# A change to a kernel

A Trainium2 kernel in raw Bass. Each change is traced through the code before it is run; then its result is given, and at the end why.

## The inputs

From the reference program:

~~~python
kernel_name = 'mk_xattn_ffn_d1_seqx_r4_1f0990'
~~~

The reference program's inputs, by name, type and shape:

~~~text
x: float32 [16, 256, 512]
ctx_2048: float32 [16, 256, 512]
L0_xattn_Wq: float32 [512, 512]
L0_xattn_bq: float32 [512]
L0_xattn_Wk: float32 [512, 512]
L0_xattn_bk: float32 [512]
L0_xattn_Wv: float32 [512, 512]
L0_xattn_bv: float32 [512]
L0_xattn_Wo: float32 [512, 512]
L0_xattn_bo: float32 [512]
L0_ffn_gate_weight: float32 [8, 512]
L0_ffn_gate_up_weights: float32 [8, 704, 512]
L0_ffn_down_weights: float32 [8, 512, 352]
L0_ffn_shared_gate_up: float32 [1408, 512]
L0_ffn_shared_down: float32 [512, 704]
~~~

## The kernel

This version passes the check below. Parts that the changes do not touch are left out, as marked.

~~~python
from contextlib import ExitStack
import concourse.bass as bass
from concourse import mybir
F32 = mybir.dt.float32
F32R = mybir.dt.float32r
BF16 = mybir.dt.bfloat16
F16 = mybir.dt.float16
U32 = mybir.dt.uint32
I32 = mybir.dt.int32
ALU = mybir.AluOpType
ACT = mybir.ActivationFunctionType
X = mybir.AxisListType.X
P = 128
D = 512
KC = D // P
H, HD = 16, 32
T = 16 * 256
NT = T // P
SUB = 2
BT = SUB * P
NB = T // BT
# ... lines 22 to 26 left out
FS = 704
# ... lines 28 to 35 left out
FS_CH = [(i * P, min(P, FS - i * P)) for i in range((FS + P - 1) // P)]
# ... lines 37 to 42 left out
HI, LO = 0, 1
# ... lines 44 to 67 left out
def earlier_fills(step, i):
    mine = {name for name, bank in FULL_PASS if bank == BANK_OF[step]}
    if isinstance(i, int):
# ... lines 71 to 90 left out
def build(nc, x, ctx_t, wq_t, bq, wk_t, bk, wv_t, bv, wo_t, bo, wgate_t, wgu_t, wdn_t, wsgu_t, wsdn_t, out):
    with ExitStack() as whole:
# ... lines 93 to 96 left out
        z_d = dram("z_rows", [T, D], F32)
        zt_d = dram("z_columns", [NB, P, 2 * KC, BT], F16)
        x1_d = dram("x1_rows", [T, D], F32)
        base_d = dram("base_rows", [T, D], F32)
        y_d = dram("expert_rows", [SLOTS * P, D], F32)
        token_d = dram("slot_tokens", [SLOTS * P, 1], I32)
        def sb(name, shape, dt, stack=whole):
            return stack.enter_context(nc.sbuf_tensor(name, shape, dt))
# ... lines 105 to 110 left out
        tok_scores = sb("tok_scores", [P, NT, E], F32)
        ids_col = sb("ids_col", [P, SLOTS], I32)
        pos = sb("pos", [P, TOPK, NT], U32)
# ... lines 114 to 119 stand in the diff
        wv = sb("wv", [P, 2, KC, D], F32R, one)
        wo = sb("wo", [P, 2, KC, D], F32R, one)
        wgate = sb("wgate", [P, KC, E], F32, one)
        bias3 = sb("bias3", [P, 4 * D], BF16, one)
        ones3 = sb("ones3", [P, BT], BF16, one)
        onehot = sb("onehot", [GT, P], BF16, one)
# ... lines 126 to 137 stand in the diff
        v_p = sb("v_p", [P, SUB * NG, HD], F32, one)
        sc = sb("sc", [P, SUB, NG, H], F32, one)
        ex = sc
        pr = sb("pr", [P, SUB, NG, H], F32, one)
        row_max = sb("row_max", [P, SUB, NG], F32, one)
        row_sum = sb("row_sum", [P, SUB, NG], F32, one)
        row_inv = sb("row_inv", [P, SUB, NG], F32, one)
        spread = sb("spread", [P, SUB, NG, P], F32, one)
        spread_t = sb("spread_t", [P, SUB, NG * P], F32, one)
        at_t = xn_t
        x1 = sb("x1", [P, SUB, D], F32, one)
        z = sb("z", [P, SUB, D], F32, one)
        z_t = sb("z_t", [P, KC, BT], F32, one)
        z_parts = sb("z_parts", [P, 2, KC, BT], F16, one)
        logits_t = sb("logits_t", [E, BT], F32, one)
        stats = sb("stats", [P, 2 * SUB, 6], F32, one)
        mv = sb("mv", [P, 2 * SUB, 2], F32, one)
# ... lines 155 to 161 stand in the diff
        b_raw = [x1[0:3, 0, :], x1[0:3, 1, :], z[0:3, 0, :], z[0:3, 1, :]]
        b_rest = z_t[0:3, 0:2, :].rearrange("p c t -> p (c t)")
        b_part = [z_t[0:3, 2:4, :].rearrange("p c t -> p (c t)"), z_parts[0:3, 0].rearrange("p c t -> p (c t)").bitcast(F32)]
        b_bf = z_parts[0:3, 1, 0:2].rearrange("p c t -> p (c t)").bitcast(BF16)
        one.close()
        wsgu = sb("wsgu", [P, 2, KC, 2 * FS], F16)
        wsgu_place = ExitStack()
        wsgu_in = sb("wsgu_in", [P, KC, 2 * FS], F32, wsgu_place)
        wsgu_place.close()
        wsdn = sb("wsdn", [P, len(FS_CH), D], F32)
        two = ExitStack()
        wgu_place = ExitStack()
        wgu_in = sb("wgu_in", [P, E + 1, KC, 2 * F], F32, wgu_place)
# ... lines 175 to 182 stand in the diff
        three = ExitStack()
        gate_act = sb("gate_act", [P, GB, BT], F32, three)
        sh_t = sb("sh_t", [P, len(FS_CH), BT], F32, three)
# ... lines 186 to 211 left out
        three.close()
        four = ExitStack()
        zg = sb("zg", [P, 2, D], F32, four)
        zg_t = sb("zg_t", [P, 2, 2, D], F16, four)
        silu = sb("silu", [P, 2, F], F32, four)
        act_t = sb("act_t", [P, 2, 3 * P], F32, four)
        y_sb = sb("y_sb", [P, 2, D], F32, four)
        four.close()
        comb = [wgu_in[:, i].rearrange("p c n -> p (c n)")[:, 0:CB * D].rearrange("p (b d) -> p b d", b=CB) for i in range(4)]
        comb_out = comb[3]
        two.close()
        ident_ready = sem("ident_ready")
        const_ready = sem("const_ready")
        wk_loaded, wq_loaded, wv_loaded, wo_loaded, ws_loaded = (sem(f"{n}_loaded") for n in ("wk", "wq", "wv", "wo", "ws"))
        bias_loaded = sem("bias_loaded")
        bias_ready = sem("bias_ready")
        x_loaded = sem("x_loaded")
        res_loaded = sem("res_loaded")
        x1_stored = sem("x1_stored")
        zt_stored = sem("zt_stored")
        cx_loaded = sem("cx_loaded")
        wk_split, wq_split, wv_split, wo_split = (sem(f"{n}_split") for n in ("wk", "wq", "wv", "wo"))
        cx_split = sem("cx_split")
# ... lines 235 to 239 left out
        xn_ready = sem("xn_ready")
# ... lines 241 to 247 left out
        sh_loaded = [sem("sh_loaded0"), sem("sh_loaded1")]
# ... lines 249 to 253 left out
        dve_own = sem("dve_own")
# ... lines 255 to 261 left out
        def wait_drained(eng, step, block):
            eng.wait_ge(drained[BANK_OF[step]], earlier_fills(step, block) + 1)
# ... lines 264 to 283 left out
        wsdn_loaded = sem("wsdn_loaded")
        ws_rep_ready, ws_rep_turned = sem("ws_rep_ready"), sem("ws_rep_turned")
        ws_scaled = sem("ws_scaled")
        ws_high, ws_low = sem("ws_high"), sem("ws_low")
# ... lines 288 to 318 left out
        def rows(dram_ap, i):
            return dram_ap[bass.ds(i * BT, BT), :].rearrange("(s p) d -> p s d", p=P)
        @block.sync
        def _(sp):
            def load_x(i):
                sp.dma_start(x_sb[:, :, :], rows(x, i)).then_inc(x_loaded, 16)
            def load_res(i):
                sp.dma_start(x_res[:, :, :], rows(x, i)).then_inc(res_loaded, 16)
            def load_cx(i):
                sp.dma_start(cx_in[:, :, :], cx_v[:, :, bass.ds(i * BT, BT)]).then_inc(cx_loaded, 16)
            def load_w(w, src, done):
                sp.dma_start(w, src.rearrange("(c p) n -> p c n", p=P)).then_inc(done, 16)
            load_x(0)
            load_cx(0)
            load_w(wk_in, wk_t, wk_loaded)
            load_w(wq_in, wq_t, wq_loaded)
            load_w(wv_in, wv_t, wv_loaded)
            load_res(0)
            sp.wait_ge(xn_ready, SUB)
            load_x(1)
            load_w(wo_in, wo_t, wo_loaded)
            load_w(wgate[:, :, :], wgate_t, wo_loaded)
            sp.wait_ge(cx_split, 1)
            load_cx(1)
            sp.wait_ge(xn_ready, 2 * SUB)
            load_x(2)
            sp.wait_ge(cx_split, 2)
            load_cx(2)
            def store_columns(i):
                wait_drained(sp, "Z0", i)
# ... lines 349 to 351 left out
                sp.dma_start(zt_d[bass.ds(i - 1, 1)].rearrange("o p c t -> p (o c t)"), z_parts[:, :, :, :].rearrange("p h c t -> p (h c t)")).then_inc(zt_stored, 16)
            def body(i, behind, ahead, ahead2, ahead3):
                if behind:
                    store_columns(i)
                if ahead3:
                    sp.wait_ge(xn_ready, (i + 2) * SUB + SUB)
                    load_x(i + 3)
                if ahead3:
                    sp.wait_ge(cx_split, i + 3)
                    settle(sp)
                    load_cx(i + 3)
                wait_drained(sp, "O1", i)
                settle(sp)
                if ahead:
                    load_res(i + 1)
                sp.dma_start(rows(x1_d, i), x1[:, :, :]).then_inc(x1_stored, 16)
# ... lines 368 to 373 stand in the diff
            body(NB - 3, True, True, True, False)
# ... lines 375 to 389 stand in the diff
                sp.dma_start(rows(base_d, i), base[:, b, :, :]).then_inc(base_stored[b], 16)
                if more:
# ... lines 392 to 403 stand in the diff
            sp.dma_start(token_d.rearrange("(j p) o -> j (p o)", p=P), zero_id[:, :]).then_inc(zero_stored, 16)
            converted = CONVERT_FROM + E // 2
            with sp.Fori(0, converted // 2) as k:
# ... lines 407 to 413 left out
            with sp.Fori(0, SLOTS // 2) as k:
                for b in range(2):
# ... lines 416 to 418 left out
                    sp.dma_start(y_d[bass.ds(j * P, P), :], y_sb[:, b, :]).then_inc(y_stored[b], 16)
            def store_out(n, b):
                sp.wait_ge(c_done, n + 1)
                settle(sp)
                sp.dma_start(out[bass.ds(n * P, P), :], comb_out[:, b, :]).then_inc(out_stored[b], 16)
# ... lines 424 to 435 left out
        def _(pe):
            def mm(o, l, r, start, stop):
                return nc.tensor.matmul(o, l, r, start=start, stop=stop)
            PARTS = ((HI, HI), (HI, LO), (LO, HI))
            def project(name, w, src, part, i, chunks):
                for c in chunks:
# ... lines 442 to 444 left out
                    oc = bank_ap(step)[:, c % 2 * BT:(c % 2 + 1) * BT]
                    for kc in range(KC):
                        for wp, sp_ in PARTS:
                            mm(oc, w[:, wp, kc, c * P:(c + 1) * P], src[:, sp_, kc, :],
                               kc == 0 and (wp, sp_) == PARTS[0], False)
                    if isinstance(i, int) and i < 0 and c == 0:
                        pe.wait_ge(bias_ready, {"K": 1, "Q": 2, "V": 3}[name])
                    last = mm(oc, bias3[:, part * D + c * P:part * D + (c + 1) * P], ones3[:, :], False, True)
                    if c % 2 == 1:
                        last.then_inc(full[BANK_OF[step]], 1)
            def turn_x(i):
                for s in range(SUB):
                    step = f"X{s}"
                    wait_free(pe, step, i)
                    pe.wait_ge(xn_ready, (i + 1) * SUB + (s + 1))
# ... lines 460 to 462 left out
            def project_k(i, chunks):
                if chunks[0] == 0:
                    pe.wait_ge(cx_split, i + 2)
# ... lines 466 to 471 left out
            def turn_z(i):
                for s in range(SUB):
                    step = f"Z{s}"
                    wait_free(pe, step, i)
                    pe.wait_ge(z_ready, (i - 1) * SUB + (s + 1))
                    for kc in range(KC):
                        last = nc.tensor.transpose(bank_ap(step)[:, kc * P:(kc + 1) * P], z[:, s, kc * P:(kc + 1) * P], ident[:, :])
                    last.then_inc(full[BANK_OF[step]], 1)
            def route(i):
                wait_free(pe, "L", i)
                wait_drained(pe, "Z0", i)
                wait_drained(pe, "Z1", i)
                for kc in range(KC):
                    last = mm(bank_ap("L")[0:E, 0:BT], wgate[:, kc, :], z_t[:, kc, :], kc == 0, kc == KC - 1)
                last.then_inc(full[BANK_OF["L"]], 1)
            def turn_logits(i):
                wait_free(pe, "LT", i)
                settle(pe)
                for s in range(SUB):
                    last = nc.tensor.transpose(bank_ap("LT")[:, s * E:(s + 1) * E], logits_t[:, s * P:(s + 1) * P], ident[0:E, 0:E])
                last.then_inc(full[BANK_OF["LT"]], 1)
# ... lines 493 to 531 left out
            def project_out(s, i):
                step = f"O{s}"
                wait_free(pe, step, i)
                if isinstance(i, int) and i == NB - 1:
                    pe.wait_ge(ws_scaled, 1)
                pe.wait_ge(at_split, i * SUB + (s + 1))
                mm(bank_ap(step), ones3[:, 0:P], bias3[:, 3 * D:4 * D], True, False)
                for kc in range(KC):
                    for ap, wp in PARTS:
                        last = mm(bank_ap(step), at_t[:, ap, kc, s * P:(s + 1) * P], wo[:, wp, kc, :],
                                  False, kc == KC - 1 and (ap, wp) == PARTS[-1])
# ... lines 543 to 549 stand in the diff
                scores(0, i, (0,))
                for n in range(SUB * NU):
                    if n + 1 < SUB * NU:
                        scores((n + 1) // NU, i, ((n + 1) % NU,))
                    if ahead:
                        (project_k if n < KC else project_q)(i, (n % KC,))
                transpose_weights(0, i)
                if ahead:
# ... lines 558 to 563 stand in the diff
                if isinstance(i, int) and i == NB - 1:
                    wait_free(pe, "O1", i)
                    pe.wait_ge(ws_rep_ready, 1)
                    nc.tensor.transpose(bank_ap("O1")[:, 0:P], ws_rep, ident[:, :]).then_inc(ws_rep_turned, 1)
                if behind:
                    route(i)
                attend(0, i)
                attend(1, i)
                if ahead:
                    project("V", wv, cx_t, 2, i, (2, 3))
                if behind:
                    turn_logits(i)
                if isinstance(i, int) and i == 0:
                    pe.wait_ge(wo_split, 1)
                    pe.wait_ge(bias_ready, 4)
                project_out(0, i)
                project_out(1, i)
# ... lines 581 to 587 left out
            project("V", wv, cx_t, 2, -1, range(KC))
            pe.wait_ge(const_ready, 1)
            pe.wait_ge(wo_loaded, 32)
# ... lines 591 to 600 stand in the diff
                if not (isinstance(i, int) and i == 0):
                    pe.wait_ge(sh_out, (i - 1) * SH_STEPS + (step + 1))
            def gate_up(i, b, fs):
                for f in fs:
                    f0, fn = FS_CH[f]
                    sh_free(i, f)
                    for half in range(2):
                        for kc in range(KC):
                            for wp, zp in PARTS:
                                last = mm(sh_bank(f)[0:fn, half * BT:(half + 1) * BT], wsgu[:, wp, kc, half * FS + f0:half * FS + f0 + fn],
                                          zt_in[:, b, zp, kc, :], kc == 0 and (wp, zp) == PARTS[0], kc == KC - 1 and (wp, zp) == PARTS[-1])
                    last.then_inc(sh_full, 1)
            def down(i, b):
                n = len(FS_CH)
                for fs in (range(n - 1), range(n - 1, n)):
                    for s in range(SUB):
                        if fs[0] == 0:
                            sh_free(i, n + s)
                        for f in fs:
# ... lines 620 to 622 left out
                            last = mm(sh_bank(n + s), sh_t[0:fn, f, s * P:(s + 1) * P], wsdn[0:fn, f, :], f == 0, f == n - 1)
                        if fs[0] == n - 1:
                            last.then_inc(sh_full, 1)
            def shared(i, b, k):
# ... lines 627 to 639 stand in the diff
            mm(psum_b[3][:, 0:NT * E], upper[:, :], flat, True, True)
            mm(psum_b[3][:, NT * E:2 * NT * E], ones_b[:, :], flat, True, True).then_inc(r_rank, 1)
            gate_up(0, 0, range(4, 6))
            pe.wait_ge(r_ranked, 1)
            pe.wait_ge(wsdn_loaded, 32)
# ... lines 645 to 647 left out
            pe.wait_ge(sh_loaded[0], 2 * 32 + 32)
            gate_up(4, 0, range(4))
# ... lines 650 to 652 left out
            gate_up(4, 0, range(4, 6))
# ... lines 654 to 663 left out
            def turn_rows(j, b, k):
                pe.wait_ge(g_loaded[b], k * 16 + 16)
                if not (isinstance(j, int) and j == 0):
                    pe.wait_ge(t_out, j)
                for kc in range(KC):
                    last = nc.tensor.transpose(t_bank[:, kc * P:(kc + 1) * P], zg[:, b, kc * P:(kc + 1) * P], ident[:, :])
                last.then_inc(t_full, 1)
            def open_expert(j, b):
                e = pe.value_load(slot_expert[0:1, bass.ds(j, 1)], min_val=0, max_val=E - 1)
                pe.wait_ge(t_out, j + 1)
                if not (isinstance(j, int) and j < 2):
                    pe.wait_ge(g_out, j - 1)
                for kc in range(KC):
                    for zp, wp in PARTS:
                        for half in range(2):
                            last = mm(g_bank(b, half), zg_t[:, b, zp, kc * P:(kc + 1) * P],
                                      wgu[:, bass.ds(e * UNIT + ((wp * KC + kc) * 2 + half) * F, F)],
                                      kc == 0 and (zp, wp) == PARTS[0], kc == KC - 1 and (zp, wp) == PARTS[-1])
                last.then_inc(g_full, 1)
                return e
            def turn_act(j, b):
                pe.wait_ge(g_out, j + 1)
                if not (isinstance(j, int) and j == 0):
# ... lines 687 to 690 left out
            def close_expert(j, b):
                e = pe.value_load(slot_expert[0:1, bass.ds(j, 1)], min_val=0, max_val=E - 1)
                pe.wait_ge(a_out, j + 1)
                if not (isinstance(j, int) and j == 0):
# ... lines 695 to 732 left out
        def _(act):
            def copy(o, i_):
                return nc.scalar.activation(o, i_, ACT.Copy)
# ... lines 736 to 740 left out
            def z_out(i):
                if not (isinstance(i, int) and i == 1):
                    act.wait_ge(zt_stored, (i - 1) * 16)
                for s in range(SUB):
# ... lines 745 to 747 left out
                    nc.scalar.activation(z_parts[:, HI, :, s * P:(s + 1) * P], turned, ACT.Copy, scale=2.0 ** Z_EXP).then_inc(zt_high, 1)
            def x_out(i):
                for s in range(SUB):
                    wait_full(act, f"X{s}", i)
                    copy(xn_t[:, HI, :, s * P:(s + 1) * P], bank_ap(f"X{s}").rearrange("p (c t) -> p c t", c=KC)).then_inc(xt_high, 1)
# ... lines 753 to 758 stand in the diff
            def weights_out(s, i):
                for u in range(NU):
                    step = f"T{s}{u}"
                    wait_full(act, step, i)
                    copy(spread_t[:, s, u * BANK:(u + 1) * BANK], bank_ap(step)).then_inc(drained[BANK_OF[step]], 1)
            def body(i, behind, ahead):
                if ahead:
                    x_out(i)
                for s in range(SUB):
                    act.wait_ge(shifted, i * SUB + (s + 1))
                    nc.scalar.activation(ex[:, s], sc[:, s], ACT.Exp).then_inc(exp_ready, 1)
                if ahead:
                    wait_full(act, "S13", i)
                    projected(i, "K0", k_t, 0)
                    projected(i, "K1", k_t, 1)
                weights_out(0, i)
                if behind:
                    z_out(i)
# ... lines 777 to 782 stand in the diff
                sums_out(copy, 1)
                if ahead:
                    projected(i, "V1", v_t, 1)
            for part, b in enumerate((bq, bk, bv, bo)):
                act.dma_start(b_raw[part], b.partition_broadcast(3)).then_inc(bias_loaded, 16)
            def weights_high(w, w_in, loaded, count):
                act.wait_ge(loaded, count)
                copy(w[:, HI], w_in).then_inc(w_high, 1)
# ... lines 791 to 796 left out
            weights_high(wo, wo_in, wo_loaded, 32)
            projected(-1, "V1", v_t, 1)
            body(0, False, True)
# ... lines 800 to 808 stand in the diff
            def sh_bank(step):
                return psum_a[:, step * BANK:(step + 1) * BANK] if step < 4 else psum_b[step - 4][:, :]
            def gate(i, f):
# ... lines 812 to 815 left out
                nc.scalar.activation(gate_act[0:fn, f % GB, :], sh_bank(f)[0:fn, 0:BT], ACT.Silu, scale=ws_scale[0:fn, 3:4]).then_inc(silu_ready, 1)
# ... lines 817 to 819 left out
            def weights_high16(i, f):
                e, c = half_of(i, f)
                act.wait_ge(w_low16, e * 2 + 1)
                act.activation(wgu[:, bass.ds(e * UNIT + c * 2 * F, 4 * F)], wgu_in[:, bass.ds(e + 1, 1), c:c + 2, :].rearrange("p o c n -> p (o c n)"),
                               ACT.Copy, scale=w_scale[:, 2:3]).then_inc(w_high16, 1)
# ... lines 825 to 833 left out
            def rows_high(j, b):
                act.wait_ge(t_full, j + 1)
                nc.scalar.activation(zg_t[:, b, HI, :], psum_b[0][:, :], ACT.Copy, scale=2.0 ** Z_EXP).then_inc(zg_high, 1)
            def step(j, b, k):
                act.wait_ge(g_full, j + 1)
                nc.scalar.activation(silu[:, b, :], psum_a[:, 2 * b * BANK:2 * b * BANK + F], ACT.Silu, scale=w_scale[:, 3:4]).then_inc(g_silu, 1)
                if not (isinstance(j, int) and j == SLOTS - 1):
                    rows_high(j + 1, 1 - b)
                if not (isinstance(j, int) and j == 0):
# ... lines 843 to 846 left out
            def rows_out(j, b, k):
                act.wait_ge(d_full, j + 1)
                if not (isinstance(j, int) and j < 2):
# ... lines 850 to 881 left out
        def _(dve):
# ... lines 883 to 885 left out
            def split_bias(part):
                raw = b_raw[part]
                link(V.tensor_copy(b_bf, raw))
                link(V.tensor_copy(b_part[0], b_bf))
                link(V.tensor_tensor(b_rest, raw, b_part[0], ALU.subtract))
                link(V.tensor_copy(b_bf, b_rest))
                link(V.tensor_copy(b_part[1], b_bf))
                link(V.tensor_tensor(b_rest, b_rest, b_part[1], ALU.subtract))
                link(V.tensor_scalar(raw, b_part[0], ident[0:3, 0:1], None, ALU.mult))
                link(V.scalar_tensor_tensor(out=b_part[1], in0=b_part[1], scalar=ident[0:3, 1:2], in1=raw, op0=ALU.mult, op1=ALU.add))
                link(V.scalar_tensor_tensor(out=raw, in0=b_rest, scalar=ident[0:3, 2:3], in1=b_part[1], op0=ALU.mult, op1=ALU.add))
                V.tensor_copy(bias3[0:3, part * D:(part + 1) * D], raw).then_inc(bias_ready, 1)
            def x_stats(i):
                dve.wait_ge(x_loaded, i * 16 + 16)
                for s in range(SUB):
                    mark(V.bn_stats(stats[:, s, :], x_sb[:, s, :]))
# ... lines 902 to 905 left out
            def normalise_x(i):
                for s in range(SUB):
                    dve.wait_ge(rstd_ready, stat_no(i, 0, s))
                    V.tensor_scalar(xn[:, s, :], x_sb[:, s, :], mv[:, s, 0:1], rstd[:, s:s + 1], ALU.subtract, ALU.mult).then_inc(xn_ready, 1)
# ... lines 910 to 921 left out
            def shift(i, s):
# ... lines 923 to 925 left out
                V.tensor_tensor(sc[:, s], sc[:, s], row_max[:, s, :].unsqueeze(2).broadcast_to([P, NG, H]), ALU.subtract).then_inc(shifted, 1)
            def softmax(i, s):
# ... lines 928 to 930 left out
                V.tensor_tensor(pr[:, s], ex[:, s], row_inv[:, s, :].unsqueeze(2).broadcast_to([P, NG, H]), ALU.mult).then_inc(pr_ready, 1)
            def find_scale(scale, turned):
                power, up, down = (scale[:, n:n + 1].bitcast(U32) for n in (1, 2, 3))
                link(V.tensor_reduce(out=scale[:, 0:1], in_=turned, axis=X, op=ALU.max))
                link(V.tensor_scalar(power, scale[:, 0:1].bitcast(U32), EXPONENT, None, ALU.bitwise_and))
                link(V.tensor_scalar(power, power, float(SMALLEST << 23), None, ALU.max))
                mark(V.tensor_scalar(up, power, -1.0, float((2 * 127 + W_EXP) << 23), ALU.mult, ALU.add))
                link(V.tensor_scalar(down, power, float((W_EXP + Z_EXP) << 23), None, ALU.subtract))
            def z_low(i):
                for s in range(SUB):
                    dve.wait_ge(zt_high, (i - 1) * SUB + (s + 1))
                    V.scalar_tensor_tensor(out=z_parts[:, LO, :, s * P:(s + 1) * P], in0=bank_ap(f"Z{s}").rearrange("p (c t) -> p c t", c=KC),
                                           scalar=2.0 ** Z_EXP, in1=z_parts[:, HI, :, s * P:(s + 1) * P],
                                           op0=ALU.mult, op1=ALU.subtract).then_inc(drained[BANK_OF[f"Z{s}"]], 1)
            def logits_out(i):
                wait_full(dve, "L", i)
                V.tensor_copy(logits_t[:, :], bank_ap("L")[0:E, 0:BT]).then_inc(drained[BANK_OF["L"]], 1)
            def turned_logits_out(i):
                wait_full(dve, "LT", i)
                V.tensor_copy(tok_scores[:, bass.ds((i - 1) * SUB, SUB), :], bank_ap("LT")[:, 0:SUB * E].rearrange("p (s e) -> p s e", s=SUB)).then_inc(drained[BANK_OF["LT"]], 1)
# ... lines 951 to 956 stand in the diff
                own_scores(i, 0, range(NU))
                shift(i, 0)
# ... lines 959 to 963 left out
                shift(i, 1)
                if ahead2:
# ... lines 966 to 976 stand in the diff
                    dve.wait_ge(ws_loaded, 16)
                    link(V.tensor_reduce(out=ws_scale[:, 0:1], in_=wsgu_in[:, :, :].rearrange("p c n -> p (c n)"), axis=X, op=ALU.max, apply_absolute_value=True))
                    V.tensor_copy(ws_rep, ws_scale[:, 0:1].broadcast_to([P, P])).then_inc(ws_rep_ready, 1)
                    dve.wait_ge(ws_rep_turned, 1)
                    find_scale(ws_scale, bank_ap("O1")[:, 0:P])
                    dve.sem_inc(ws_scaled, 1)
                wait_full(dve, "VT1", i)
                if ahead:
                    projected(i, "V0", v_t, 0)
                if behind:
                    logits_out(i)
                wait_full(dve, "P0", i)
                if not (isinstance(i, int) and i == 0):
                    dve.wait_ge(x1_stored, i * 16)
                    dve.wait_ge(z_stored, i * 16)
                sums_out(V.tensor_copy, 0)
                for s in range(SUB):
                    hi, lo = (at_t[:, part, :, s * P:(s + 1) * P] for part in (HI, LO))
                    raw = at_raw[:, :, s * P:(s + 1) * P]
                    wait_drained(dve, f"P{s}", i)
                    link(V.tensor_copy(hi, raw))
                    low(V, lo, raw, hi).then_inc(at_split, 1)
# ... lines 999 to 1004 stand in the diff
                    wait_drained(dve, f"O{s}", i)
                    link(V.bn_stats(stats[:, SUB + s, :], x1[:, s, :]))
                    settle(dve)
                    V.bn_aggr(mv[:, SUB + s, :], stats[:, SUB + s, :]).then_inc(stat_ready, 1)
                for s in range(SUB):
                    dve.wait_ge(rstd_ready, stat_no(i, 1, s))
                    V.tensor_scalar(z[:, s, :], x1[:, s, :], mv[:, SUB + s, 0:1], rstd[:, SUB + s:SUB + s + 1], ALU.subtract, ALU.mult).then_inc(z_ready, 1)
            def x_low(i):
                for s in range(SUB):
                    dve.wait_ge(xt_high, (i + 1) * SUB + (s + 1))
                    low(V, xn_t[:, LO, :, s * P:(s + 1) * P], bank_ap(f"X{s}").rearrange("p (c t) -> p c t", c=KC),
                        xn_t[:, HI, :, s * P:(s + 1) * P]).then_inc(drained[BANK_OF[f"X{s}"]], 1)
# ... lines 1017 to 1019 left out
            low(V, wk[:, LO], wk_in, wk[:, HI]).then_inc(wk_split, 1)
            x_low(-1)
            dve.wait_ge(bias_loaded, 16 * 4)
# ... lines 1023 to 1032 stand in the diff
            body(0, False, True, True)
            DVE_SIGNALS = 12
            with dve.Fori(1, NB - 2) as i:
                own_.enter(i - 1, DVE_SIGNALS)
                body(i, True, True, True)
# ... lines 1038 to 1047 stand in the diff
            wait_drained(dve, "LT", NB)
            dve.wait_ge(z_stored, 16 * NB)
            dve.wait_ge(x1_stored, 16 * NB)
            dve.wait_ge(zt_stored, 16 * NB)
            link(V.tensor_reduce(out=d_m[:, :], in_=tok_scores[:, :, :], axis=X, op=ALU.max))
            V.tensor_tensor(d_s[:, :, :], tok_scores[:, :, :], d_m[:, :].unsqueeze(2).broadcast_to([P, NT, E]), ALU.subtract).then_inc(r_shift, 1)
# ... lines 1054 to 1058 left out
            link(V.tensor_tensor(d_s[:, :, :], d_s[:, :, :], d_m[:, :].unsqueeze(2).broadcast_to([P, NT, E]), ALU.mult))
# ... lines 1060 to 1075 left out
            for e in range(E):
                mark(V.tensor_tensor_scan(out=run[:, :, e], data0=ones_f[:, :], data1=tot[:, :, e], initial=0.0, op0=ALU.mult, op1=ALU.add))
# ... lines 1078 to 1081 left out
            link(V.tensor_tensor_scan(out=tiles_of[:, 1, :], data0=ones_f[:, 0:E], data1=tiles_of[:, 0, :], initial=0.0, op0=ALU.mult, op1=ALU.add))
            link(V.tensor_tensor(tiles_of[:, 2, :], tiles_of[:, 1, :], tiles_of[:, 0, :], ALU.subtract))
            link(V.tensor_scalar(tiles_of[:, 3, :], tiles_of[:, 2, :], float(P), None, ALU.mult))
# ... lines 1085 to 1089 left out
            link(V.tensor_tensor(rank[:, :, :], rank[:, :, :], tot[:, :, :], ALU.subtract))
            link(V.tensor_tensor(rank[:, :, :], rank[:, :, :], tiles_of[:, 3, :].unsqueeze(1).broadcast_to([P, NT, E]), ALU.add))
            for k in range(TOPK):
                link(V.tensor_tensor(picked[:, k], picked[:, k], rank[:, :, :], ALU.mult))
# ... lines 1094 to 1097 left out
            def gate_times_up(i, f):
                fn = FS_CH[f][1]
                dve.wait_ge(silu_ready, i * len(FS_CH) + (f + 1))
                V.scalar_tensor_tensor(out=sh_t[0:fn, f, :], in0=sh_bank(f)[0:fn, BT:2 * BT], scalar=ws_scale[0:fn, 3:4],
                                       in1=gate_act[0:fn, f % GB, :], op0=ALU.mult, op1=ALU.mult).then_inc(sh_out, 1)
            def add_shared(i, b):
                for s in range(SUB):
                    n = len(FS_CH) + s
                    dve.wait_ge(sh_full, i * SH_STEPS + (n + 1))
                    V.tensor_tensor(base[:, b, s, :], sh_bank(n), base[:, b, s, :], ALU.add).then_inc(sh_out, 1)
# ... lines 1108 to 1111 left out
            def weights_low16(i, f):
                e, c = (i - CONVERT_FROM) * 2 + f // 2, f % 2 * 2
                dve.wait_ge(w_high16, (i - CONVERT_FROM) * 4 + (f + 1))
                V.scalar_tensor_tensor(out=wgu[:, bass.ds(e * UNIT + (KC + c) * 2 * F, 4 * F)], in0=wgu_in[:, bass.ds(e + 1, 1), c:c + 2, :].rearrange("p o c n -> p (o c n)"),
                                       scalar=w_scale[:, 2:3], in1=wgu[:, bass.ds(e * UNIT + c * 2 * F, 4 * F)], op0=ALU.mult, op1=ALU.subtract).then_inc(w_low16, 1)
            def shared_block(i, b, k, after):
# ... lines 1118 to 1120 left out
                dve.wait_ge(sh_loaded[b], k * 32 + 32)
# ... lines 1122 to 1148 left out
            def index_out(j, b, k):
                if not (isinstance(j, int) and j < 2):
                    dve.wait_ge(g_loaded[b], k * 16)
                V.tensor_copy(gather_ix[:, b:b + 1], ids_col[:, bass.ds(j, 1)]).then_inc(g_ix, 1)
            def rows_low(j, b):
                dve.wait_ge(zg_high, j + 1)
                V.scalar_tensor_tensor(out=zg_t[:, b, LO, :], in0=t_bank[:, :], scalar=2.0 ** Z_EXP, in1=zg_t[:, b, HI, :],
                                       op0=ALU.mult, op1=ALU.subtract).then_inc(t_out, 1)
            def gated(j, b):
                dve.wait_ge(g_silu, j + 1)
                V.scalar_tensor_tensor(out=silu[:, b, :], in0=psum_a[:, (2 * b + 1) * BANK:(2 * b + 1) * BANK + F], scalar=w_scale[:, 3:4],
                                       in1=silu[:, b, :], op0=ALU.mult, op1=ALU.mult).then_inc(g_out, 1)
# ... lines 1161 to 1176 left out
            def combine(n, b, k):
# ... lines 1178 to 1183 left out
                V.scalar_tensor_tensor(out=comb_out[:, b, :], in0=comb[1][:, b, :], scalar=top_w[:, bass.ds(n, 1), 1],
                                       in1=comb[2][:, b, :], op0=ALU.mult, op1=ALU.add).then_inc(c_done, 1)
            n = 0
            for i, tiles in zip(range(SHARED_FIRST, NB), TAIL_TILES):
# ... lines 1188 to 1192 left out
                dve.wait_ge(sh_loaded[i % 2], (i // 2) * 32 + 32)
# ... lines 1194 to 1198 left out
        def _(pool):
# ... lines 1200 to 1211 left out
            G.affine_select(out=ident[:, :], in_=ident[:, :], compare_op=ALU.not_equal, fill=1.0, base=0,
# ... lines 1213 to 1215 left out
            def split_context(i):
                if not (isinstance(i, int) and i == 0):
                    wait_full(pool, "V1", i - 2)
# ... lines 1219 to 1221 left out
                link(G.tensor_copy(cx_t[:, HI], cx_in[:, :, :]))
                low(G, cx_t[:, LO], cx_in[:, :, :], cx_t[:, HI]).then_inc(cx_split, 1)
            split_context(0)
            def weights_low(n, w, w_in, done):
                pool.wait_ge(w_high, n)
                low(G, w[:, LO], w_in, w[:, HI]).then_inc(done, 1)
            weights_low(2, wq, wq_in, wq_split)
            weights_low(3, wv, wv_in, wv_split)
# ... lines 1230 to 1232 left out
            for tile, dims in ((onehot, [[1, P]]), (other, [[0, UG], [1, P]])):
                link(G.affine_select(out=tile[:], in_=tile[:], compare_op=ALU.is_ge, fill=0.0, base=0, pattern=dims, channel_multiplier=-H))
                link(G.affine_select(out=tile[:], in_=tile[:], compare_op=ALU.is_ge, fill=0.0, base=H - 1,
                                     pattern=[[-st, n] for st, n in dims], channel_multiplier=H))
# ... lines 1237 to 1243 stand in the diff
                        inverse_std(s, stat_no(i + 2, 0, s))
                for s in range(SUB):
                    pool.wait_ge(pr_ready, i * SUB + (s + 1))
                    for u in range(NU):
                        G.tensor_tensor(spread[:, s, u * UG:(u + 1) * UG, :].rearrange("p r (t g) -> p r t g", t=GT),
                                        pr[:, s, u * UG:(u + 1) * UG, :].unsqueeze(2).broadcast_to([P, UG, GT, H]),
                                        own[:, :].unsqueeze(1).unsqueeze(3).broadcast_to([P, UG, GT, H]), ALU.mult).then_inc(spread_ready, 1)
                if ahead2:
                    split_context(i + 2)
                for s in range(SUB):
                    inverse_std(SUB + s, stat_no(i, 1, s))
# ... lines 1255 to 1260 stand in the diff
                own_.enter(i - 1, POOL_SIGNALS)
                body(i, True)
            own_.leave(NB - 3)
            body(NB - 2, False)
            body(NB - 1, False)
            pool.wait_ge(x1_stored, 16 * NB)
            pool.wait_ge(z_stored, 16 * NB)
            pool.wait_ge(zt_stored, 16 * NB)
            wait_drained(pool, "LT", NB)
            mark(G.iota(iota_e[:, :], [[1, E]], base=0, channel_multiplier=0, allow_small_or_imprecise_dtypes=True))
            mark(G.iota(iota_slot[:, :], [[1, SLOTS]], base=0, channel_multiplier=0, allow_small_or_imprecise_dtypes=True))
            mark(G.iota(iota_rows[:, :], [[P, NT]], base=0, channel_multiplier=0, allow_small_or_imprecise_dtypes=True))
            mark(G.iota(tok_id[:, :], [[P, NT]], base=0, channel_multiplier=1))
# ... lines 1274 to 1276 left out
            G.affine_select(out=upper[:, :], in_=upper[:, :], compare_op=ALU.is_gt, fill=0.0, base=0,
# ... lines 1278 to 1280 left out
            def stage(n, b):
                link(G.tensor_copy(pos_ix[:, b, :], pos[:, :, bass.ds(n, 1)].rearrange("p k o -> p (k o)")))
            def scatter(n, b, k):
                if not (isinstance(k, int) and k == 0):
                    pool.wait_ge(ids_scattered[b], k * (16 * TOPK))
                mark(G.tensor_copy(tok_ix[:, b:b + 1], tok_id[:, bass.ds(n, 1)]))
                stage(n, b)
                settle(pool)
                for pick in range(TOPK):
                    pool.indirect_dma_start(out=token_d[:, :], out_offset=bass.IndirectOffsetOnAxis(ap=pos_ix[:, b, pick:pick + 1], axis=0),
# ... lines 1291 to 1301 left out
            def gather(j, b):
                pool.wait_ge(g_ix, j + 1)
                if not (isinstance(j, int) and j < 2):
                    pool.wait_ge(t_full, j - 1)
                settle(pool)
                pool.indirect_dma_start(out=zg[:, b, :], out_offset=None, in_=z_d[:, :],
                                        in_offset=bass.IndirectOffsetOnAxis(ap=gather_ix[:, b:b + 1], axis=0)).then_inc(g_loaded[b], 16)
# ... lines 1309 to 1315 left out
            def fetch(n, b):
# ... lines 1317 to 1320 left out
                for pick in range(TOPK):
                    pool.indirect_dma_start(out=comb[pick][:, b, :], out_offset=None, in_=y_d[:, :],
                                            in_offset=bass.IndirectOffsetOnAxis(ap=pos_ix[:, b, pick:pick + 1], axis=0)).then_inc(c_loaded[b], 16)
# ... lines 1324 to 1359 left out
~~~

## The check

Each version is built for the chip and then run in the instruction-level simulator with its race detector on. The run must end, and the outputs must be finite and agree with the reference within bounds. A version can fail by a data race, a semaphore race, a deadlock, NaN or inf, wrong values, a read of memory that it has not written, or a refusal by the build. The simulator fills memory that was never written with NaN and refuses most reads of bytes that still belong to an earlier tile.

## Change 1, to the kernel above

~~~diff
--- before.py
+++ after.py
@@ -114,6 +114,13 @@
         top_w = sb("top_w", [P, NT, 8], F32)
         slot_expert = sb("slot_expert", [P, SLOTS], I32)
         ws_scale, w_scale = sb("ws_scale", [P, 4], F32), sb("w_scale", [P, 4], F32)
+        early = ExitStack()
+        x_sb = sb("x_sb", [P, SUB, D], F32, early)
+        cx_in = sb("cx_in", [P, KC, BT], F32, early)
+        cx_t = sb("cx_t", [P, 2, KC, BT], F32R, early)
+        early.close()
+        zt_in = sb("zt_in", [P, 2, 2, KC, BT], F16)
+        base = sb("base", [P, 2, SUB, D], F32)
         one = ExitStack()
         wq = sb("wq", [P, 2, KC, D], F32R, one)
         wk = sb("wk", [P, 2, KC, D], F32R, one)
@@ -126,12 +133,9 @@
         other = sb("other", [GT, UG, P], BF16, one)
         own = sb("own", [P, GT], F32, one)
         neg_half = sb("neg_half", [P, 1], F32, one)
-        x_sb = sb("x_sb", [P, SUB, D], F32, one)
         x_res = sb("x_res", [P, SUB, D], F32, one)
         xn = sb("xn", [P, SUB, D], F32, one)
         xn_t = sb("xn_t", [P, 2, KC, BT], F32R, one)
-        cx_in = sb("cx_in", [P, KC, BT], F32, one)
-        cx_t = sb("cx_t", [P, 2, KC, BT], F32R, one)
         qv_t = sb("qv_t", [2 * HD, BT, H], F32, one)
         q_t, v_t = qv_t[0:HD], qv_t[HD:2 * HD]
         k_t = sb("k_t", [HD, BT, H], F32, one)
@@ -155,7 +159,7 @@
         var_eps = sb("var_eps", [P, 2 * SUB], F32, one)
         rstd = sb("rstd", [P, 2 * SUB], F32, one)
         at_raw = z[:, :, :].rearrange("p s (c t) -> p (s c) t", t=BT)
-        ws_rep = x_sb[:, 0, 0:P]
+        ws_rep = xn[:, 0, 0:P]
         w_in = ([spread[:, s].rearrange("p (c r) n -> p c (r n)", c=KC) for s in range(SUB)]
                 + [spread_t[:, s].rearrange("p (c n) -> p c n", c=KC) for s in range(SUB)])
         wk_in, wq_in, wv_in, wo_in = w_in
@@ -175,8 +179,6 @@
         wgu_place.close()
         wgu = sb("wgu", [P, E * UNIT], F16, two)
         wdn = sb("wdn", [P, len(F_CH), E * D], F32, two)
-        zt_in = sb("zt_in", [P, 2, 2, KC, BT], F16, two)
-        base = sb("base", [P, 2, SUB, D], F32, two)
         gather_ix = sb("gather_ix", [P, 2], I32, two)
         pos_ix = sb("pos_ix", [P, STAGES, TOPK], U32, two)
         tok_ix = sb("tok_ix", [P, STAGES], I32, two)
@@ -368,6 +370,9 @@
                 sp.wait_ge(z_ready, i * SUB + SUB)
                 settle(sp)
                 sp.dma_start(rows(z_d, i), z[:, :, :]).then_inc(z_stored, 16)
+            def load_block(i, b):
+                sp.dma_start(zt_in[:, b].rearrange("p h c t -> p (h c) t"), zt_d[bass.ds(i, 1)].rearrange("o p c t -> p (o c) t")).then_inc(sh_loaded[b], 16)
+                sp.dma_start(base[:, b, :, :], rows(x1_d, i)).then_inc(sh_loaded[b], 16)
             body(0, False, True, True, True)
             with sp.Fori(1, NB - 3) as i:
                 body(i, True, True, True, True)
@@ -375,15 +380,22 @@
             body(NB - 2, True, True, False, False)
             wait_full(sp, "V1", NB - 2)
             load_w(wsgu_in[:, :, :], wsgu_t, ws_loaded)
+            sp.wait_ge(cx_split, NB)
+            sp.wait_ge(xn_ready, NB * SUB)
+            sp.wait_ge(zt_stored, 16 * 2)
+            sp.wait_ge(x1_stored, 16 * 2)
+            load_block(0, 0)
+            load_block(1, 1)
             body(NB - 1, True, False, False, False)
+            sp.wait_ge(ws_low, KC)
+            whole_ch = FS // P
+            load_w(wsdn[:, 0:whole_ch, :], wsdn_t[0:whole_ch * P, :], wsdn_loaded)
+            sp.dma_start(wsdn[0:FS - whole_ch * P, whole_ch, :], wsdn_t[whole_ch * P:FS, :]).then_inc(wsdn_loaded, 16)
             store_columns(NB)
             sp.wait_ge(x1_stored, 16 * NB)
             sp.wait_ge(z_stored, 16 * NB)
             sp.wait_ge(zt_stored, 16 * NB)
             wait_drained(sp, "LT", NB)
-            def load_block(i, b):
-                sp.dma_start(zt_in[:, b].rearrange("p h c t -> p (h c) t"), zt_d[bass.ds(i, 1)].rearrange("o p c t -> p (o c) t")).then_inc(sh_loaded[b], 16)
-                sp.dma_start(base[:, b, :, :], rows(x1_d, i)).then_inc(sh_loaded[b], 16)
             def store_base(i, b, k, more):
                 sp.wait_ge(sh_out, i * SH_STEPS + SH_STEPS)
                 settle(sp)
@@ -392,12 +404,6 @@
                     sp.wait_ge(base_stored[b], k * 16 + 16)
                     settle(sp)
                     load_block(i + 2, b)
-            load_block(0, 0)
-            load_block(1, 1)
-            sp.wait_ge(ws_low, KC)
-            whole_ch = FS // P
-            load_w(wsdn[:, 0:whole_ch, :], wsdn_t[0:whole_ch * P, :], wsdn_loaded)
-            sp.dma_start(wsdn[0:FS - whole_ch * P, whole_ch, :], wsdn_t[whole_ch * P:FS, :]).then_inc(wsdn_loaded, 16)
             for e in range(E):
                 sp.dma_start(wgu_in[:, e + 1], wgu_t[:, e, :].rearrange("(c p) n -> p c n", p=P)).then_inc(wgu_loaded, 16)
             sp.wait_ge(const2_ready, 1)
@@ -543,7 +549,7 @@
                 last.then_inc(full[BANK_OF[step]], 1)
             def body(i, behind, ahead):
                 if isinstance(i, int) and i == 0:
-                    for step in ("Q0", "Q1", "V0", "V1"):
+                    for step in ("Q0", "Q1"):
                         wait_drained(pe, step, -1)
                 if ahead:
                     turn_x(i)
@@ -558,6 +564,9 @@
                     project("V", wv, cx_t, 2, i, (0, 1))
                 if behind:
                     turn_z(i)
+                if isinstance(i, int) and i == 0:
+                    for step in ("V0", "V1"):
+                        wait_drained(pe, step, -1)
                 v_pairs(0, i)
                 transpose_weights(1, i)
                 v_pairs(1, i)
@@ -591,10 +600,6 @@
             body(0, False, True)
             with pe.Fori(1, NB - 1) as i:
                 body(i, True, True)
-            body(NB - 1, True, False)
-            turn_z(NB)
-            route(NB)
-            turn_logits(NB)
             def sh_bank(step):
                 return psum_a[:, step * BANK:(step + 1) * BANK] if step < 4 else psum_b[step - 4][:, :]
             def sh_free(i, step):
@@ -627,13 +632,18 @@
                 pe.wait_ge(sh_loaded[b], k * 32 + 32)
                 gate_up(i, b, range(len(FS_CH)))
                 down(i, b)
-            for step in ("P0", "P1", "T12", "T13", "O0", "O1"):
+            body(NB - 1, True, False)
+            for step in ("P0", "P1", "T12", "T13"):
                 wait_drained(pe, step, NB - 1)
-            wait_drained(pe, "LT", NB)
-            wait_drained(pe, "Z0", NB)
             pe.wait_ge(ws_low, KC)
             pe.wait_ge(sh_loaded[0], 32)
-            gate_up(0, 0, range(4))
+            gate_up(0, 0, range(2))
+            turn_z(NB)
+            gate_up(0, 0, range(2, 4))
+            route(NB)
+            turn_logits(NB)
+            for step, i in (("O0", NB - 1), ("O1", NB - 1), ("LT", NB), ("Z0", NB)):
+                wait_drained(pe, step, i)
             pe.wait_ge(r_cnt, 1)
             pe.wait_ge(const2_ready, 1)
             flat = cnt_b[:, :, :].rearrange("p n e -> p (n e)")
@@ -753,6 +763,9 @@
             def projected(i, step, dst, b):
                 wait_full(act, step, i)
                 heads_out(step, dst, b)
+            def shared_high(kcs):
+                for kc in kcs:
+                    nc.scalar.activation(wsgu[:, HI, kc, :], wsgu_in[:, kc, :], ACT.Copy, scale=ws_scale[:, 2:3]).then_inc(ws_high, 1)
             def pairs_out(s, i):
                 wait_full(act, f"VT{s}", i)
                 copy(v_p[:, s * NG:(s + 1) * NG, :], bank_ap(f"VT{s}").rearrange("p (g d) -> p g d", d=HD)).then_inc(drained[BANK_OF[f"VT{s}"]], 1)
@@ -777,6 +790,9 @@
                 pairs_out(0, i)
                 weights_out(1, i)
                 pairs_out(1, i)
+                if isinstance(i, int) and i == NB - 1:
+                    act.wait_ge(ws_scaled, 1)
+                    shared_high((0, 1))
                 wait_full(act, "P1", i)
                 if not (isinstance(i, int) and i == 0):
                     act.wait_ge(z_stored, i * 16)
@@ -800,9 +816,7 @@
             with act.Fori(1, NB - 1) as i:
                 body(i, True, True)
             body(NB - 1, True, False)
-            act.wait_ge(ws_scaled, 1)
-            for kc in range(KC):
-                nc.scalar.activation(wsgu[:, HI, kc, :], wsgu_in[:, kc, :], ACT.Copy, scale=ws_scale[:, 2:3]).then_inc(ws_high, 1)
+            shared_high((2, 3))
             z_out(NB)
             act.wait_ge(r_shift, 1)
             nc.scalar.activation(d_s[:, :, :], d_s[:, :, :], ACT.Exp).then_inc(r_exp, 1)
@@ -951,6 +965,10 @@
             def projected(i, step, dst, b):
                 wait_full(dve, step, i)
                 heads_out(step, dst, b)
+            def shared_low(kc):
+                dve.wait_ge(ws_high, kc + 1)
+                V.scalar_tensor_tensor(out=wsgu[:, LO, kc, :], in0=wsgu_in[:, kc, :], scalar=ws_scale[:, 2:3], in1=wsgu[:, HI, kc, :],
+                                       op0=ALU.mult, op1=ALU.subtract).then_inc(ws_low, 1)
             def body(i, behind, ahead, ahead2):
                 if ahead:
                     x_low(i)
@@ -966,11 +984,11 @@
                     wait_full(dve, "X1", i)
                     normalise_x(i + 2)
                 softmax(i, 1)
-                if isinstance(i, int) and i == 0:
-                    split_bias(3)
                 if ahead:
                     projected(i, "Q0", q_t, 0)
                     projected(i, "Q1", q_t, 1)
+                if isinstance(i, int) and i == 0:
+                    split_bias(3)
                 if behind:
                     z_low(i)
                 if isinstance(i, int) and i == NB - 1:
@@ -999,6 +1017,9 @@
                 if behind:
                     turned_logits_out(i)
                 for s in range(SUB):
+                    if isinstance(i, int) and i == NB - 1:
+                        shared_low(2 * s)
+                        shared_low(2 * s + 1)
                     wait_full(dve, f"O{s}", i)
                     dve.wait_ge(res_loaded, i * 16 + 16)
                     V.tensor_tensor(x1[:, s, :], bank_ap(f"O{s}"), x_res[:, s, :], ALU.add).then_inc(drained[BANK_OF[f"O{s}"]], 1)
@@ -1023,10 +1044,10 @@
             dve.wait_ge(ident_ready, 1)
             split_bias(1)
             split_bias(0)
+            split_bias(2)
             x_stats(1)
             wait_full(dve, "X1", -1)
             normalise_x(1)
-            split_bias(2)
             projected(-1, "Q0", q_t, 0)
             projected(-1, "Q1", q_t, 1)
             projected(-1, "V0", v_t, 0)
@@ -1038,10 +1059,6 @@
             own_.leave(NB - 3)
             body(NB - 2, True, True, False)
             body(NB - 1, True, False, False)
-            for kc in range(KC):
-                dve.wait_ge(ws_high, kc + 1)
-                V.scalar_tensor_tensor(out=wsgu[:, LO, kc, :], in0=wsgu_in[:, kc, :], scalar=ws_scale[:, 2:3], in1=wsgu[:, HI, kc, :],
-                                       op0=ALU.mult, op1=ALU.subtract).then_inc(ws_low, 1)
             z_low(NB)
             logits_out(NB)
             turned_logits_out(NB)
@@ -1237,7 +1254,6 @@
             link(G.affine_select(out=own[:, :], in_=own[:, :], compare_op=ALU.is_ge, fill=0.0, base=0, pattern=[[-H, GT]], channel_multiplier=1))
             link(G.affine_select(out=own[:, :], in_=own[:, :], compare_op=ALU.is_ge, fill=0.0, base=H - 1, pattern=[[H, GT]], channel_multiplier=-1))
             G.tensor_scalar(other[:, :, :], other[:, :, :], 1.0, -MASKED, ALU.subtract, ALU.mult).then_inc(const_ready, 1)
-            weights_low(4, wo, wo_in, wo_split)
             def body(i, ahead2):
                 if ahead2:
                     for s in range(SUB):
@@ -1255,6 +1271,7 @@
             for n in range(SUB):
                 inverse_std(n, SUB + n + 1)
             split_context(1)
+            weights_low(4, wo, wo_in, wo_split)
             body(0, True)
             POOL_SIGNALS = 2 * SUB + 1
             with pool.Fori(1, NB - 2) as i:
~~~

### Trace

1. Hunks in order.
   - Allocation: x_sb, cx_in and cx_t go to a closed stack `early`. zt_in and base take that place in the outer stack, out of `two`.
   - ws_rep moves from x_sb to xn.
   - sp: load_block(0,0) and load_block(1,1) come before body(NB-1), behind waits on cx_split, xn_ready, zt_stored and x1_stored. The wsdn loads come before store_columns(NB).
   - PE: the V0/V1 drain waits move to before v_pairs(0). gate_up(0,0) is split in two around turn_z(NB), ahead of route. The O0, O1, LT and Z0 waits come after that.
   - act: shared_high(0,1) inside body(NB-1), (2,3) after it.
   - DVE: shared_low inside the O loop; split_bias(3) after Q0/Q1; split_bias(2) before x_stats(1).
   - pool: weights_low(4) after split_context(1).

2. Space. x_sb is 2\*512\*4 = 4096 B, cx_in is 4\*256\*4 = 4096, cx_t is 2\*4\*256\*4 = 8192, together 16384. zt_in is 2\*2\*4\*256\*2 = 8192 and base is 2\*2\*512\*4 = 8192, together 16384. `one` starts 16384 later and loses 16384. `two` starts 16384 later and loses 16384. Both ends stay where they were, so no growth. zt_in lies exactly on x_sb and cx_in, and base on cx_t.

3. May the early load_block overwrite live data? NB = 4096/256 = 16.
   - x_sb: the last load is load_x(15), issued in body(12). normalise_x runs for blocks 0 to 15, two increments each, so `xn_ready` ends at 32 = NB\*SUB. The statistics reads feed rstd, which each normalise waits on.
   - cx_in and cx_t writes: split_context runs for 0, 1 and i+2 with i to 13, so 16 increments; `sp.wait_ge(cx_split, NB)` takes the last one, which is on the instruction that reads cx_in and writes LO. The HI copy is linked before it.
   - cx_t reads: the last are project("V", ..., NB-2, (2,3)), and `wait_full(sp, "V1", NB - 2)` stands before. Matmuls complete in order, so the K and V0 reads are done too.
   In body(15) `ahead` is False, so nothing touches these bytes again.

4. Do the DRAM sources exist? load_block reads zt_d and x1_d blocks 0 and 1. A wait of 32 on a shared DMA semaphore could be filled by a later store's partial increments. For x1, DVE waits `x1_stored, i*16` before x1 is overwritten, so store k+1 is issued only after store k has counted in full. For zt, z_out(i) waits `zt_stored, (i - 1) * 16` likewise. So 32 means the first two stores landed.

5. ws_rep on xn. The last xn write is normalise_x(15) in body(13); its reader is turn_x in PE body(14). DVE passed x_low(14), which waits xt_high, which follows the X fills. In body(15) DVE writes the 128 columns, PE waits ws_rep_ready, and nobody normalises again. xn lies beyond the four 16384 B weights, while wsgu_in ends at 2\*22528 = 45056 of that region, so the wsgu load does not hit it.

6. wsgu written during body(15). wsgu spans 0..22528 over wq and part of wk; wsgu_in spans 22528..45056 over wk and wv. wo starts at 49152 and is still read by project_out(15): untouched. wq, wk and wv had their last reads by V1 full of block 14, and ws_scaled follows ws_loaded, which follows that wait. No live weight is lost.

7. Can the act wait on ws_scaled close a cycle? act in body(15) passes z_out, pairs_out(0), weights_out(1), pairs_out(1), then waits ws_scaled. DVE reaches find_scale after z_low(15), needing zt_high (already given), ws_loaded and ws_rep_turned. PE gives the latter after v_pairs(1), behind `wait_free(pe, "O1", i)`. Steps filled by then are drained by act before the wait, or by DVE in z_low or earlier. P1 is filled after that transpose, so it cannot be among them. The wait is met.

8. shared_low counts. For s=0 it waits ws_high 1 and 2, given before act's P1 copy. For s=1 it waits 3 and 4, given after body(15) on act. Act needs there P1 full and z_stored 240, both independent of O0's drain and of x1 block 15: z_stored 240 comes from sp body(14). ws_high is raised in kc order 0..3. ws_scale column 2 was marked and followed by a link before sem_inc, so it has landed. ws_low reaches 4 before O1 is drained.

9. The sp tail. body(15) waits O1 drained, then x1 and z stores, then `ws_low, KC`, already met. wsdn covers 22528..34816, inside wsgu_in and dead wk and wv. All readers of wsgu_in are done: each low waits its high. store_columns(NB) then waits Z0, not dependent on wsdn. The wgu_in loads still sit behind the x1, z, zt and LT waits. Where wdn is loaded, now 16384 B higher, is left out.

10. PE tail. The first gate_up needs ws_low 4 and sh_loaded[0] 32; neither needs turn_z(NB). zt_in block 0 is read by PE under that wait. It writes psum_a banks 0 and 1, then turn_z(NB) writes Z0 and Z1, then banks 2 and 3 are filled before Z, L and LT are drained. Do any of Z, L, LT, O sit in psum_a? BANK_OF is left out. The old list P0, P1, T12, T13, O0, O1, LT, Z0 has eight entries for eight banks. turn_logits waits only on LT's bank before it reads logits_t, so L probably shares LT's bank. Z1's bank cannot be read off; this stays open. Act reads the gate banks only after z_out(NB) and the r_shift wait, so it does not need them earlier. No cycle appears: z_out(NB) needs turn_z(NB), which follows a gate_up that needs of act nothing later than shared_high(2,3), issued before z_out(NB).

11. Start. v_t is first read by v_pairs(0,0), so V0/V1 waits placed right before it guard it; Q waits stay for scores. Any bank reuse in between goes through wait_free. split_bias order stays 1, 0, 2, 3, so bias_ready 1, 2, 3 still mean K, Q, V. split_bias(3) works in z, z_t and z_parts; in body(0) no Z step runs and at_raw is written later. PE waits bias_ready 4 only before project_out(0), after Q1 has been projected.

12. weights_low(4). wo_in is spread_t[:,1], first overwritten by weights_out(1,0), which needs spread that pool writes later in its own order, in body(0). Act reaches w_high 4 before body(0) and needs no wo_split. split_context(1) waits V1 full of -1, which needs wv_split, given earlier. PE waits wo_split only before project_out(0).

13. Weighing. No fault is shown by the printed lines. The riskiest access is load_block's DMA over cx_t, closed by `wait_full(sp, "V1", NB - 2)` with `sp.wait_ge(cx_split, NB)`. Open risks are the unseen bank map for Z1 against gate_up banks 0 to 3, and the unseen wdn load. The forecast is that this version should pass.

Verdict before the run: it passes the check (chance of passing: 81 in 100).

### Result

The version failed with a data race.

~~~text
RaceCondition: Single-core race (core 0)
WRITE(z) without proper synchronization with prior op READ(z) which is DVE instruction #101, but this WRITE is only synchronized with DVE instructions through #100.
Prior Instruction I-6018 : DVE TensorCopy wait:S[dve_own]>=48 out=[dt.bfloat16@bias3_set+1536:[[2048, 3], [1, 512]]] in=[dt.float32@z_set+512:[[1024, 3], [1, 512]]]  update:S[bias_ready]++1
Current Instruction I-6026 : DVE TensorCopy wait:S[full_A0]>=5 out=[dt.float32@z_set:[[1024, 32], [256, 4], [32, 4], [1, 8]]] in=[dt.float32@psum_a_set:[[2048, 32], [4, 4], [16, 32]]] 
~~~

## Trying a fix

The prior READ, DVE #101, is the last copy of `split_bias(3)`: it reads `b_raw[3]`, row 1 of z, and raises `bias_ready`. The WRITE, I-6026, is `sums_out(V.tensor_copy, 0)` filling `at_raw`, the same bytes of z; its wait, `full_A0` at 5, does not cover #101. Queue order alone is no proof. Before the change, Q0 and Q1 drains followed `split_bias(3)`, and likely reached PE before `attend`. Moving it behind them removed that link: PE meets `bias_ready` 4 only before `project_out(0, i)`, after both attends. Trace step 11 dismissed this. ACT's `sums_out(copy, 1)` likely has the same gap. PE must count 4 before `attend(0, i)`, so that P0 and P1 full carry it to both writers; separate waits on DVE and ACT would also do.

~~~diff
--- before.py
+++ after.py
@@ -577,4 +577,6 @@
                 if behind:
                     route(i)
+                if isinstance(i, int) and i == 0:
+                    pe.wait_ge(bias_ready, 4)
                 attend(0, i)
                 attend(1, i)
@@ -585,5 +587,4 @@
                 if isinstance(i, int) and i == 0:
                     pe.wait_ge(wo_split, 1)
-                    pe.wait_ge(bias_ready, 4)
                 project_out(0, i)
                 project_out(1, i)
~~~

PE counts the fourth `bias_ready` before P0 and P1 are filled, so both `sums_out` writers follow the read of z, and `project_out` stays guarded. No cycle appears: `split_bias(3)` needs only Q1 and earlier fills, which PE issues before `attend`. Counts and space do not move. What remains is a second fault hidden behind this one, above all the unprinted bank map at the PE tail. Chance of passing: 82 in 100.

The patched version passed the check.

The pass bears out the fault on DVE's side; the order for ACT's `sums_out(copy, 1)` was not tested alone. This is a cure by real order, not run on a chip. It gives up, in block 0, the overlap of the last bias split with both attends and the V projection that follows. That the writer is `sums_out(V.tensor_copy, 0)`, and that it fills `at_raw`, rests on left-out lines. So does the reading that the two attends raise the fills of P0 and P1. The bytes of the write and of the read overlap but are not the same: by the message, the write takes 8 of every 32 elements in the first half of each 256-element chunk, and only its third and fourth chunks lie in the row that the copy reads.

## Why change 1 failed

The deciding rule comes from the message: program order on DVE does not order a read before a later write. Until the change, signals that DVE raised after the bias copy likely vouched for it. The Trainium skill's VectorE page describes a pipeline flush after every operation, yet warns that a next operation that is not held starts earlier. If no unprinted wait orders it, the ScalarE write could change `z` on a chip while the DVE copy still reads it.

The trace in hindsight. Step 11 went wrong. It closed the moved `split_bias(3)` with "in body(0) no Z step runs and at_raw is written later". "Later" is issue order on DVE, taken as completion. Step 13 carried this over into "No fault is shown by the printed lines". That `at_raw` and `b_raw` both lie in `z` is printed, and so is the last copy without `link`. Listing who waits for the value 4 of its signal would have shown that no such wait stood ahead of either attend. In body(0) the `z_stored` wait is skipped too, so no printed wait specific to `z` stood before either `sums_out`.

The step checked the order of the `bias_ready` values and the temporaries against Z steps, but not which later DVE signal still covered the final read. The patched version makes PE wait for the copy's own signal ahead of both attends.

To carry over. When a block whose last instruction only signals another engine is moved past other signalling instructions, find for each scratch buffer it reads the wait that puts the next writer, on its own engine and on others, after that signal or after the signal of a later compute instruction of the same engine, directly or through another engine, or else an explicit drain in between (for a writer on another engine, with a wait, directly or through another engine, on the drain's signal or a later one).
